# A change to a kernel

A Trainium2 kernel in raw Bass. Each change is traced through the code before it is run; then its result is given, and at the end why.

## The inputs

The reference program's inputs, by name, type and shape:

~~~text
L0_attn_query: float32 [4, 1024, 256]
L0_attn_w_q: float32 [256, 2048]
L0_attn_b_q: float32 [2048]
L0_attn_w_k: float32 [256, 2048]
L0_attn_b_k: float32 [2048]
L0_attn_w_v: float32 [256, 2048]
L0_attn_b_v: float32 [2048]
L0_attn_w_o: float32 [2048, 256]
L0_attn_b_o: float32 [256]
L0_ffn_W_router: float32 [256, 8]
L0_ffn_We_gate: float32 [8, 256, 176]
L0_ffn_We_up: float32 [8, 256, 176]
L0_ffn_We_down: float32 [8, 176, 256]
L0_ffn_Ws_gate: float32 [256, 352]
L0_ffn_Ws_up: float32 [256, 352]
L0_ffn_Ws_down: float32 [352, 256]
~~~

## The kernel

This version passes the check below. Parts that the changes do not touch are left out, as marked.

~~~python
from contextlib import ExitStack
import concourse.bass as bass
from concourse import mybir
F32 = mybir.dt.float32
F32R = mybir.dt.float32r
ALU = mybir.AluOpType
ACT = mybir.ActivationFunctionType
AX = mybir.AxisListType
P = 128
BANK = 512
def wait_alone(engine, passed, signal, count):
    engine.wait_ge(signal, count)
    if not isinstance(count, int):
        engine.sem_inc(passed, 1)
TENSOR_ORDER = (
    "s t t o0a t p s s t p s t p q1a k1a p t t p t s s p t p t s p v0 v1 t s v2 p p o0b",
    "q1b p t k1b t t p v3 o1a s t p s p s p s t t t q2a p p t t s s p t p o1b p s t t s p",
    "t p k2a q2b p p k2b",
)
BANKS = 4
TURN_BUFFERS = 3
SCALAR_LAG = {"x": 0, "q": 2.0, "k": 2.0, "v": 2.0, "score": 4.0, "turn": 1.5, "unit_end": 0.5}
VECTOR_LAG = {"x": 0, "q": 3.0, "k": 3.0, "v": 3.0, "o": 2.0, "score": 1.0, "inverse": 5.0, "turn": 2.5, "unit_end": 1.5}
def first_column(s):
    return min(max(s["kb"] - 4 * s["quad"], 0), 2) * P
def is_edge(s):
    return s["kb"] == 4 * s["quad"] + 3
def attention_schedule(refresh=False, first=False):
    count = {"slot_full": 0, "proj_low_done": 0, "exp_done": 0, "turn": 0, "unit": 0, "output_added": 0}
    def take(kind):
        count[kind] += 1
        return count[kind] - 1
    scored = [(h, g, i) for h in range(2) for g in range(2) for i in range(4)]
    units = [(1, 1), (0, 0), (0, 1), (1, 0)]
    blocks = [(u, kb) for u, (_, g) in enumerate(units) for kb in range(4 * g + 4)]
    first_turn = [blocks.index((u, 0)) for u in range(4)]
    steps, products = [], 0
    for word in " ".join(TENSOR_ORDER).split():
        if word == "s":
            row = take("exp_done")
            h, g, i = scored[row]
            s = dict(kind="score", head=h, quad=g, i=i, row=row, frees=("exp_done", row + 1))
        elif word in "tp":
            nth = take("turn") if word == "t" else products
            products += word == "p"
            u, kb = blocks[nth]
            h, g = units[u]
            s = dict(kind="turn" if word == "t" else "pv", head=h, quad=g, kb=kb, turn=nth, unit=u,
                     row=4 * u, last=kb == 4 * g + 3)
        else:
            s = dict(kind=word[0], head=int(word[1]) if word[0] in "qk" else 0,
                     part=int(word[1]) if word[0] == "v" else "ab".index(word[2]))
            if word[0] == "o":
                nth = take("output_added")
                s.update(j=nth, frees=("output_added", nth + 1))
            else:
                nth = take("proj_low_done")
                s.update(proj=nth, frees=("proj_low_done", nth + 1))
        if "frees" in s:
            s["full"] = take("slot_full")
        steps.append(dict(s, place=len(steps)))
    count["unit"] = len(units)
    used = [-BANKS + i for i in range(BANKS)]
    for s in steps:
        if "frees" in s:
            size = 2 if s["kind"] == "score" and s["quad"] == 1 else 1
            s["bank"] = min(range(0, BANKS, size), key=lambda k: max(used[k:k + size]))
            s["banks"] = size
            used[s["bank"]:s["bank"] + size] = [s["full"]] * size
    if refresh:
        at = next(k for k, s in enumerate(steps) if s["kind"] == "q" and s["head"] == 2)
        steps[at:at] = [dict(kind="x", c=c, bank=2 * c, banks=2, frees=("xt_low_done", c + 1), place=at) for c in range(2)]
    if first:
        steps = [s for s in steps if s["kind"] != "o" and s.get("unit") != 0]
        for k, s in enumerate(s for s in steps if "full" in s):
            s["full"] = k + count["output_added"]
    last = {}
    for lap in range(2):
        for s in steps:
            if "frees" in s:
                mine = range(s["bank"], s["bank"] + s["banks"])
                s["free"] = {}
                for k in mine:
                    if k in last:
                        (name, nth), of_lap = last[k]
                        nth -= count.get(name, 0) * (lap - of_lap)
                        s["free"][name] = max(s["free"].get(name, nth), nth)
                    last[k] = (s["frees"], lap)
    return steps, count
def engine_order(steps, lag):
    items, part = [], 0
    for k, s in enumerate(steps):
        part += (s["kind"] == "x") != (k > 0 and steps[k - 1]["kind"] == "x")
        kinds = [s["kind"]] + ["inverse"] * (s["kind"] == "score") + ["unit_end"] * (s["kind"] == "pv" and s["last"])
        items += [((part, s["place"] + lag[kind]), kind, s) for kind in kinds if kind in lag]
    return [item[1:] for item in sorted(items, key=lambda item: item[0])]
def layer(nc, query, w_q, b_q, w_k, b_k, w_v, b_v, w_o, b_o, w_router, we_gate, we_up, we_down,
          ws_gate, ws_up, ws_down, out):
    B, T, D = query.shape
    HD = P
    H = w_q.shape[1] // HD
    PAIRS = H // 2
    DC = D // P
    TB = T // P
    E, _, DE = we_gate.shape
    FT = E * DE + ws_gate.shape[1]
    NCH = (FT + P - 1) // P
    assert (D, TB, HD) == (2 * P, 8, P) and H % 2 == 0
    SCALE = float(HD) ** -0.5
    MASKED = -1e10 / SCALE
    STEPS, COUNT = attention_schedule()
    LAST_STEPS, _ = attention_schedule(refresh=True)
    FIRST_STEPS, _ = attention_schedule(first=True)
    SLOTS, ROWS, TURNS, UNITS, PROJ, OUTS = (
        COUNT[k] for k in ("slot_full", "exp_done", "turn", "unit", "proj_low_done", "output_added"))
    TAIL = [s for s in STEPS if s["kind"] in ("turn", "pv") and s["unit"] == 0]
    TAIL += [dict(s, full=k, bank=k, banks=1, free={"exp_done": 0, "proj_low_done": 0, "output_added": 0})
             for k, s in enumerate(s for s in STEPS if s["kind"] == "o")]
    TAIL = [dict(s, place=k) for k, s in enumerate(TAIL)]
    X_STEPS = [s for s in LAST_STEPS if s["kind"] == "x"]
    HEAD = [dict(s, head=0, full=OUTS - 4 + k, proj=k - 4, bank=k, banks=1, free={})
            for k, s in enumerate(s for s in STEPS if s["head"] == 2 and s["kind"] in "qk")]
    BEFORE = [dict(s, free={}) for s in X_STEPS] + HEAD
    def nth_full(kinds, head=None, steps=STEPS):
        return 1 + max(s["full"] for s in steps if s["kind"] in kinds and head in (None, s["head"]))
    def nth_proj(kind, head, part):
        return 1 + next(s["proj"] for s in STEPS
                        if "proj" in s and (s["kind"], s["head"], s["part"]) == (kind, head, part))
    ctx = ExitStack()
    with ctx:
        def sem(name):
            return ctx.enter_context(nc.semaphore(name))
        totals = {}
        def counted(name, total):
            s = sem(name)
            totals[name] = (s, total)
            return s
        def credit(engine, *names):
            left_out = sum(s["kind"] == "turn" and s["unit"] == 0 for s in STEPS)
            more = dict(slot_full=OUTS - len(HEAD), proj_high=-len(HEAD), proj_low_done=-len(HEAD),
                        w_high=-3, wv_ready=-1, wqk0_ready=-1, wqk1_ready=-1, output_added=OUTS,
                        turned=left_out, pv_done=left_out, turn_high=left_out, turn_low_done=left_out,
                        unit_high=1, unit_low_done=1)
            for name in names:
                s, total = totals[name]
                if total + more.get(name, 0) > 0:
                    engine.sem_inc(s, total + more.get(name, 0))
        slot_full = counted("slot_full", SLOTS)
        turned = counted("turned", TURNS)
        pv_done = counted("pv_done", TURNS)
        exp_done = counted("exp_done", ROWS)
        turn_high = counted("turn_high", TURNS)
        unit_high = counted("unit_high", UNITS)
        proj_high = counted("proj_high", PROJ)
        part_max = counted("part_max", ROWS)
        shift_ready = counted("shift_ready", ROWS)
        inverse_ready = counted("inverse_ready", ROWS)
        turn_low_done = counted("turn_low_done", TURNS)
        unit_low_done = counted("unit_low_done", UNITS)
        proj_low_done = counted("proj_low_done", PROJ)
        output_added = counted("output_added", OUTS)
        divided = counted("divided", ROWS)
        w_high = counted("w_high", 4)
        wv_ready = counted("wv_ready", 1)
        wqk_ready = [counted(f"wqk{h}_ready", 1) for h in range(2)]
        wo_ready = counted("wo_ready", 1)
        raw_qk = [sem(f"raw_qk{h}") for h in range(2)]
        raw_v = sem("raw_v")
        raw_o = sem("raw_o")
        xt_full = counted("xt_full", DC)
        xt_high = counted("xt_high", DC)
        xt_low_done = counted("xt_low_done", DC)
        x_staged = sem("x_staged")
        consts_in = sem("consts_in")
        bias_in = sem("bias_in")
        bias_turned = sem("bias_turned")
        stream_in = sem("stream_in")
        passed = sem("passed")
        ident_zero = sem("ident_zero")
        ident_ready = sem("ident_ready")
        free_event = {"proj_low_done": proj_low_done, "exp_done": exp_done, "output_added": output_added,
                      "xt_low_done": xt_low_done}
        def at(name, n, i):
            return n * totals[name][1] + totals[name][1] + i
        def head_at(n, i):
            if isinstance(n, int):
                return slice((2 * n + i + H) % H, (2 * n + i + H) % H + 1)
            return bass.ds((n * 2 + (i + H)) % H, 1)
        def stream_block(n):
            return (n - 1) // PAIRS * TB
        def sb(stack, name, shape, dt=F32):
            return stack.enter_context(nc.sbuf_tensor(name, shape, dt))
        stream = sb(ctx, "stream", [P, B * TB, D])
        x_stage = sb(ctx, "x_stage", [P, TB, D])
        ident = sb(ctx, "ident", [P, P])
        bo_rows = sb(ctx, "bo_rows", [P, D])
        raw_ffn = [sb(ctx, f"raw_ffn{i}", [P, max(FT, NCH // 2 * D)]) for i in range(3)]
        raw_ffn.append(x_stage[:].rearrange("p t d -> p (t d)"))
        ffn_in = [sem(f"ffn_in{i}") for i in range(4)]
        ffn_weights = (we_gate, we_up, we_down, ws_gate, ws_up, ws_down)
        with ExitStack() as st:
            maskneg = sb(st, "maskneg", [P, P])
            bias_cols = sb(st, "bias_cols", [P, 3, H])
            bias_rows = sb(st, "bias_rows", [3 * H, HD])
            xT = [sb(st, f"xT_{p}", [P, DC, T], F32R) for p in ("high", "low")]
            raw_wqk = [sb(st, f"raw_wqk{h}", [P, 2, DC, HD]) for h in range(2)]
            raw_wv = sb(st, "raw_wv", [P, DC, 2 * HD])
            raw_wo = sb(st, "raw_wo", [P, 2, D])
            wqk = [[sb(st, f"wqk{h}_{p}", [P, 2, DC, HD], F32R) for p in ("high", "low")] for h in range(2)]
            wv = [sb(st, f"wv_{p}", [P, DC, 2 * HD], F32R) for p in ("high", "low")]
            wo = [sb(st, f"wo_{p}", [P, 2, D], F32R) for p in ("high", "low")]
            qT = [[sb(st, f"qT{h}_{p}", [P, T], F32R) for p in ("high", "low")] for h in range(2)]
            kT = [[sb(st, f"kT{h}_{p}", [P, T], F32R) for p in ("high", "low")] for h in range(2)]
            v = [sb(st, f"v_{p}", [P, TB, 2 * HD], F32R) for p in ("high", "low")]
            probs = [sb(st, f"probs{g}", [P, 4, 4 * (g + 1) * P]) for g in range(2)]
            probsT = [[sb(st, f"probsT{i}_{p}", [P, 4 * P], F32R) for p in ("high", "low")] for i in range(TURN_BUFFERS)]
            edgeT = [sb(st, f"edgeT_{p}", [P, 2 * P], F32R) for p in ("high", "low")]
            headT = [sb(st, f"headT_{p}", [P, 2, T], F32R) for p in ("high", "low")]
# ... lines 219 to 222 left out
            banks = st.enter_context(nc.psum_tensor("banks", [P, BANKS * BANK], F32))
            turnP = [st.enter_context(nc.psum_tensor(f"turnP{i}", [P, BANK], F32)) for i in range(TURN_BUFFERS)]
            unitP = st.enter_context(nc.psum_tensor("unitP", [P, BANK], F32))
            def slot_of(s):
                return banks[:, s["bank"] * BANK:(s["bank"] + s["banks"]) * BANK]
            def turned_block(s):
                bank, lo = turnP[s["turn"] % TURN_BUFFERS], first_column(s)
                if is_edge(s):
                    return bank[:, 3 * P:], [t[:, P:] for t in edgeT], edgeT
                parts = [t[:, lo:] for t in probsT[s["turn"] % TURN_BUFFERS]]
                return bank[:, lo:], parts, parts
            def first_score(qi):
                return (qi + 1) * P % (2 * P) if qi >= 4 else 0
            def load_qk(sp, head, pair):
                for m, w in enumerate((w_q, w_k)):
                    sp.dma_start(raw_wqk[head][:, m],
                                 w.rearrange("(c p) n -> p c n", p=P)[:, :, bass.ds(pair * 2 * HD + head * HD, HD)]
                                 ).then_inc(raw_qk[head], 16)
            def load_v(sp, pair):
                sp.dma_start(raw_wv[:], w_v.rearrange("(c p) n -> p c n", p=P)[:, :, bass.ds(pair * 2 * HD, 2 * HD)]
                             ).then_inc(raw_v, 16)
            def load_x(sp, b):
                sp.dma_start(x_stage[:], query[bass.ds(b, 1)].rearrange("o (t p) d -> p (o t) d", p=P)
                             ).then_inc(x_staged, 16)
            with nc.Block() as block:
                @block.sync
                def _(sp):
                    load_x(sp, 0)
                    load_qk(sp, 0, 0)
                    for m, bias in enumerate((b_q, b_k, b_v)):
                        sp.dma_start(bias_rows[m * H:(m + 1) * H, :], bias.rearrange("(h d) -> h d", d=HD)).then_inc(bias_in, 16)
                @block.tensor
                def _(pe):
                    pe.wait_ge(bias_in, 3 * 16)
                    pe.wait_ge(ident_ready, 1)
                    pe.transpose(turnP[0][:, 0:3 * H], bias_rows[:], ident[0:3 * H, 0:3 * H]).then_inc(bias_turned, 1)
                    credit(pe, "slot_full", "turned", "pv_done", "xt_full")
                @block.scalar
                def _(act):
                    act.wait_ge(bias_turned, 1)
                    act.activation(bias_cols[:].rearrange("p m h -> p (m h)"), turnP[0][:, 0:3 * H], ACT.Copy)
                    credit(act, "exp_done", "turn_high", "unit_high", "proj_high", "xt_high")
                @block.gpsimd
                def _(pool):
                    pool.memset(ident[:], 0.0).then_inc(ident_zero, 1)
                    pool.memset(maskneg[:], 0.0).then_inc(ident_zero, 1)
                    pool.wait_ge(ident_zero, 2)
                    pool.affine_select(out=ident[:], in_=ident[:], compare_op=ALU.not_equal, fill=1.0, base=0,
                                       pattern=[[-1, P]], channel_multiplier=1).then_inc(ident_ready, 1)
                    pool.affine_select(out=maskneg[:], in_=maskneg[:], compare_op=ALU.is_ge, fill=MASKED, base=0,
                                       pattern=[[-1, P]], channel_multiplier=1).then_inc(ident_ready, 1)
                    for part in range(2):
                        pool.memset(edgeT[part][:].bitcast(F32), 0.0)
                    credit(pool, "divided", "w_high", "wo_ready")
                @block.vector
                def _(dve):
                    credit(dve, "part_max", "shift_ready", "inverse_ready", "turn_low_done", "unit_low_done",
                           "proj_low_done", "output_added", "xt_low_done")
# ... lines 281 to 288 left out
                    def loads(n, pair, after):
                        sp.wait_ge(wqk_ready[0], at("wqk0_ready", n, 0))
                        load_qk(sp, 0, after)
                        sp.wait_ge(wv_ready, at("wv_ready", n, 0))
                        load_v(sp, after)
                        sp.wait_ge(wo_ready, at("wo_ready", n, 0))
                        sp.dma_start(raw_wo[:], w_o.rearrange("(g h d) n -> d (g h) n", h=2, d=HD)[:, bass.ds(pair * 2, 2), :]
                                     ).then_inc(raw_o, 16)
                        sp.wait_ge(wqk_ready[1], at("wqk1_ready", n, 0))
                        load_qk(sp, 1, after)
# ... lines 299 to 315 left out
                    def three(dst, a, b, ra, rb, first, last):
                        for j, (x, y) in enumerate(((1, 0), (0, 0), (0, 1))):
                            made = pe.matmul(dst, a[x][ra], b[y][rb], start=first and j == 0, stop=last and j == 2)
                        return made
                    def wait_banks(n, s, batch):
                        for name, i in s["free"].items():
                            pe.wait_ge(free_event[name], at(name, batch if name == "xt_low_done" else n, i))
# ... lines 323 to 529 left out
                    def flat(t, dims):
                        return t[:].rearrange(f"p {dims} -> p ({dims})")
# ... lines 532 to 537 left out
                    def split(n, nth, piece, arrived, count):
                        parts, raw, ready = pieces[piece]
                        wait_alone(pool, passed, arrived, count)
                        pool.tensor_scalar(parts[0], raw, 1.0, 1.0, ALU.mult, ALU.mult).then_inc(w_high, 1)
                        pool.wait_ge(w_high, at("w_high", n, nth + 1))
                        pool.tensor_tensor(parts[1], raw, parts[0].bitcast(F32), ALU.subtract).then_inc(ready, 1)
                    def divide(n, head, quad):
                        for i in range(4):
                            row = 8 * head + 4 * quad + i
                            keys = (4 * quad + i + 1) * P
                            r = probs[quad][:, i, 0:keys]
                            wait_alone(pool, passed, inverse_ready, at("inverse_ready", n, row + 1))
                            pool.tensor_scalar(r, r, inverse[:, row:row + 1], 1.0, ALU.mult, ALU.mult).then_inc(divided, 1)
# ... lines 551 to 572 left out
def split_pieces(gate, up, down):
    FT, (_, NCH, D) = gate[0].shape[2], down[0].shape
    for w in (gate, up):
        for c in range(w[0].shape[1]):
            yield [(w, slice(0, P), c, 0, FT)]
    half, last = NCH // 2, NCH - 1
    yield [(down, slice(0, P), slice(0, half), 0, half * D)]
    yield [(down, slice(0, P), slice(half, last), 0, (last - half) * D),
           (down, slice(0, FT - last * P), last, (last - half) * D, NCH // 2 * D)]
def load_piece(sp, i, buf, signal, we_gate, we_up, we_down, ws_gate, ws_up, ws_down):
    E, D, DE = we_gate.shape
    DS = ws_gate.shape[1]
    ROUTED = E * DE
# ... lines 586 to 608 left out
def feed_forward(nc, passed, stream, ident, bo_rows, raw, w_in, w_router, weights, out):
    we_gate, we_up, we_down, ws_gate, ws_up, ws_down = weights
    E, D, DE = we_gate.shape
    DS = ws_gate.shape[1]
    DC = D // P
    ROUTED = E * DE
    RC = ROUTED // P
    FT = ROUTED + DS
    CHUNKS = [(c * P, min(P, FT - c * P)) for c in range((FT + P - 1) // P)]
    NCH = len(CHUNKS)
    TT = 4
    TILE = TT * P
    TILES = out.shape[0] * out.shape[1] // TILE
    EPS = 1e-5
    assert D == 2 * P and RC * P == ROUTED and NCH == 14 and E == 8 and TILES % 2 == 0
    SUM, STATS, NORM, TURN, LOGITS, PICK, MIX = 2, 3, 4, (5, 6), 7, (8, 9, 10, 11), 12
    with ExitStack() as st:
        def sb(name, shape, dt=F32):
            return st.enter_context(nc.sbuf_tensor(name, shape, dt))
        def sem(name):
            return st.enter_context(nc.semaphore(name))
# ... lines 630 to 655 left out
        gateP, upP, mixP, auxP = (st.enter_context(nc.psum_tensor(f"{name}P", [P, BANK], F32))
                                  for name in ("gate", "up", "mix", "aux"))
        yP = st.enter_context(nc.psum_tensor("yP", [P, TT, BANK], F32))
        logitP = auxP[:, 0:TT * 2 * E].rearrange("p (t e) -> p t e", e=2 * E)
        counts = {}
        def counted(name, n, before=0):
            counts[name] = (sem(f"tile_{name}"), n, before)
            return counts[name][0]
        def at(name, j, i):
            return j * counts[name][1] + (counts[name][2] + i)
        CHAIN = 20
# ... lines 667 to 700 left out
        def prepare_pe_turn(pe, t, p, c, waits=True):
            if c == 0:
                pe.wait_ge(normed, at("normed", t, 1))
                if waits:
                    pe.wait_ge(mix_kept, at("mix_kept", t, 0))
            else:
                pe.wait_ge(tok_low, at("tok_low", t, c))
            for b in range(TT):
                made = pe.transpose(auxP[:, b * P:(b + 1) * P], tok[p][:, b, c * P:(c + 1) * P], ident[:])
            made.then_inc(turned, 1)
        def prepare_pe_logits(pe, t, p):
            pe.wait_ge(tok_low, at("tok_low", t, DC))
            for b in range(TT):
                for c in range(DC):
                    for x in range(2):
                        made = pe.matmul(logitP[:, b, :], tokT[p][x][:, c, b * P:(b + 1) * P], router2[:, c, :],
                                         start=c == 0 and x == 0, stop=c == DC - 1 and x == 1)
            made.then_inc(logits_full, 1)
        def prepare_pe_mix(pe, t):
            pe.wait_ge(mixed, at("mixed", t, 1))
            for b in range(TT):
                made = pe.transpose(auxP[0:2 * E, b * P:(b + 1) * P], mix[:, b, :], ident[:])
            made.then_inc(mix_turned, 1)
        def prepare_act_high(act, t, p, c):
            act.wait_ge(turned, at("turned", t, c + 1))
            act.activation(tokT[p][0][:, c, :], auxP[:], ACT.Copy).then_inc(tok_high, 1)
        def prepare_act_exp(act, t):
            wait_alone(act, passed, exp_in, at("exp_in", t, 1))
            act.activation(score[:], score[:], ACT.Exp).then_inc(exp_out, 1)
        def prepare_dve_sum(dve, t, p):
            dve.tensor_tensor(tok[p][:], stream[:, bass.ds(t * TT, TT), :],
                              bo_rows[:].unsqueeze(1).to_broadcast([P, TT, D]), ALU.add).then_inc(tok_summed, 1)
        def prepare_dve_moments(dve, t, p):
            wait_alone(dve, passed, tok_summed, at("tok_summed", t, 1))
            for b in range(TT):
                made = dve.bn_stats(stats1[:, b, :], tok[p][:, b, :])
            made.then_inc(tok_stats, 1)
            wait_alone(dve, passed, tok_stats, at("tok_stats", t, 1))
            for b in range(TT):
                made = dve.bn_aggr(moments1[:, b, :], stats1[:, b, :])
            made.then_inc(tok_moments, 1)
        def prepare_dve_norm(dve, t, p):
            wait_alone(dve, passed, tok_rstd, at("tok_rstd", t, 1))
            for b in range(TT):
                made = dve.tensor_scalar(tok[p][:, b, :], tok[p][:, b, :], moments1[:, b, 0:1], rstd1[:, b:b + 1],
                                         ALU.subtract, ALU.mult)
            made.then_inc(normed, 1)
        def prepare_dve_low(dve, t, p, c):
            dve.wait_ge(tok_high, at("tok_high", t, c + 1))
            dve.tensor_tensor(tokT[p][1][:, c, :], auxP[:], tokT[p][0][:, c, :].bitcast(F32),
                              ALU.subtract).then_inc(tok_low, 1)
        def prepare_dve_pick(dve, t, part):
            def link(k, made):
                made.then_inc(chain, 1)
                wait_alone(dve, passed, chain, at("chain", t, k))
            def over_experts(a):
                return a[:].unsqueeze(2).to_broadcast([P, TT, E])
            def first_of_equal(k, dst, values):
                link(k, dve.tensor_tensor(dst[:], values[:], over_experts(best), ALU.is_equal))
                link(k + 1, dve.tensor_tensor(dst[:], dst[:], order[:].unsqueeze(1).to_broadcast([P, TT, E]), ALU.mult))
                link(k + 2, dve.reduce_max(best[:], dst[:], AX.X))
                link(k + 3, dve.tensor_tensor(dst[:], dst[:], over_experts(best), ALU.is_equal))
# ... lines 763 to 786 left out
        def prepare_dve_keep_mix(dve, t, p):
            dve.wait_ge(mix_turned, at("mix_turned", t, 1))
            dve.tensor_copy(mixT[p][:], auxP[0:2 * E, :]).then_inc(mix_kept, 1)
        def prepare_pool_rstd(pool, t):
            wait_alone(pool, passed, tok_moments, at("tok_moments", t, 1))
            pool.tensor_scalar(spread1[:], moments1[:, :, 1], EPS, 1.0, ALU.add, ALU.mult).then_inc(tok_spread, 1)
            pool.wait_ge(tok_spread, at("tok_spread", t, 1))
            pool.tensor_tensor(rstd1[:], spread1[:], minus_half[:], ALU.pow).then_inc(tok_rstd, 1)
        PIECES = list(split_pieces(gate, up, down))
        def raw_view(i, rows, cols, lo, hi):
            v = raw[i % 4][rows, lo:hi]
            return v.rearrange("p (c d) -> p c d", d=D) if isinstance(cols, slice) else v
        def tiles(engine, tile):
            tile(0, 0, True, False)
            with engine.Fori(0, (TILES - 2) // 2) as pair:
                tile(pair * 2 + 1, 1, False, False)
                tile(pair * 2 + 2, 0, False, False)
            tile(TILES - 1, 1, False, True)
        PIECES = list(split_pieces(gate, up, down))
        def raw_view(i, rows, cols, lo, hi):
            v = raw[i % 4][rows, lo:hi]
            return v.rearrange("p (c d) -> p c d", d=D) if isinstance(cols, slice) else v
        with nc.Block() as block:
            @block.sync
            def _(sp):
                sp.dma_start(router[:], w_router.rearrange("(c p) e -> p c e", p=P)).then_inc(consts, 16)
                for i in range(4, len(PIECES)):
                    sp.wait_ge(w_low, i - 3)
                    load_piece(sp, i, raw[i % 4], w_in[i % 4], *weights)
                flat = out.rearrange("b (t p) d -> p (b t) d", p=P)
                with sp.Fori(0, TILES) as j:
                    sp.wait_ge(result_done, at("result_done", j, 1))
                    sp.dma_start(flat[:, bass.ds(j * TT, TT), :], result).then_inc(stored, 16)
                sp.wait_ge(stored, at("stored", TILES, 0))
            @block.tensor
            def _(pe):
                def hidden(dst, w, c, p):
                    lo, m = CHUNKS[c]
                    for k in range(DC):
                        for i, (x, y) in enumerate(((1, 0), (0, 0), (0, 1))):
                            made = pe.matmul(dst[0:m], w[x][:, k, lo:lo + m], tokT[p][y][:, k, :],
                                             start=k == 0 and i == 0, stop=k == DC - 1 and i == 2)
                    return made
                def project_down(j, c):
                    m = CHUNKS[c][1]
                    pe.wait_ge(hid_low, at("hid_low", j, c + 1))
                    for t in range(TT):
                        for i, (x, y) in enumerate(((1, 0), (0, 0), (0, 1))):
                            made = pe.matmul(yP[:, t, 0:D], hid2[c % 2][x][0:m, t * P:(t + 1) * P], down[y][0:m, c, :],
                                             start=c == 0 and i == 0, stop=c == NCH - 1 and i == 2)
                    if c == NCH - 1:
                        made.then_inc(down_full, 1)
                PARTS_FOR = {0: 2, 1: 5, NCH // 2 + 1: 7}
# ... lines 840 to 882 left out
                def high(i):
                    dmas = [2, 2, 2, 2, 1, 2 + min(1, DS // P)]
                    act.wait_ge(w_in[i % 4], 16 * sum(dmas[i % 4:i + 1:4]))
                    for parts, rows, cols, lo, hi in PIECES[i]:
                        act.activation(parts[0][rows, cols, :], raw_view(i, rows, cols, lo, hi),
                                       ACT.Copy).then_inc(w_high, 1)
# ... lines 889 to 900 left out
                def tile(j, p, first, last):
                    for c in range(NCH):
                        m = CHUNKS[c][1]
                        act.wait_ge(gate_full, at("gate_full", j, c + 1))
                        act.activation(silu[c % 2][0:m], gateP[0:m], ACT.Silu).then_inc(silu_done, 1)
                        if c == LOGITS + 1 and not last:
                            prepare_act_exp(act, j + 1)
                        act.wait_ge(hid_done, at("hid_done", j, c + 1))
                        act.activation(hid2[c % 2][0][0:m], hid[c % 2][0:m], ACT.Copy).then_inc(hid_high, 1)
                        if not last:
                            if c in TURN:
                                prepare_act_high(act, j + 1, 1 - p, TURN.index(c))
# ... lines 913 to 915 left out
                def low(i):
                    before = sum(len(x) for x in PIECES[:i])
                    for k, (parts, rows, cols, lo, hi) in enumerate(PIECES[i]):
                        dve.wait_ge(w_high, before + k + 1)
                        dve.tensor_tensor(parts[1][rows, cols, :], raw_view(i, rows, cols, lo, hi),
                                          parts[0][rows, cols, :].bitcast(F32), ALU.subtract).then_inc(w_low, 1)
# ... lines 922 to 938 left out
                def add_tokens(j, p):
                    dve.wait_ge(down_full, at("down_full", j, 1))
                    dve.wait_ge(result_done, at("result_done", j, 0))
                    dve.tensor_tensor(summed, yP[:, :, 0:D], tok[p][:], ALU.add).then_inc(y_added, 1)
                def spread_of_sum(j):
                    wait_alone(dve, passed, y_added, at("y_added", j, 1))
                    for t in range(TT):
                        made = dve.bn_stats(stats2[:, t, :], summed[:, t, :])
                    made.then_inc(y_stats, 1)
                    wait_alone(dve, passed, y_stats, at("y_stats", j, 1))
                    for t in range(TT):
                        made = dve.bn_aggr(moments2[:, t, :], stats2[:, t, :])
                    made.then_inc(y_moments, 1)
# ... lines 952 to 1007 left out
                def finish(j):
                    wait_alone(pool, passed, y_moments, at("y_moments", j, 1))
                    pool.tensor_scalar(neg_mean[:], moments2[:, :, 0], -1.0, 1.0, ALU.mult, ALU.mult).then_inc(y_spread, 1)
                    pool.tensor_scalar(spread2[:], moments2[:, :, 1], EPS, 1.0, ALU.add, ALU.mult).then_inc(y_spread, 1)
                    pool.wait_ge(y_spread, at("y_spread", j, 2))
                    pool.tensor_tensor(rstd2[:], spread2[:], minus_half[:], ALU.pow).then_inc(y_rstd, 1)
                    pool.wait_ge(y_rstd, at("y_rstd", j, 1))
                    wait_alone(pool, passed, stored, at("stored", j, 0))
                    for t in range(TT):
                        made = pool.tensor_scalar(result[:, t, :], summed[:, t, :], neg_mean[:, t:t + 1], rstd2[:, t:t + 1],
                                                  ALU.add, ALU.mult)
                    made.then_inc(result_done, 1)
                def tile(j, p, first, last):
                    if not first:
                        finish(j - 1)
                    if not last:
                        prepare_pool_rstd(pool, j + 1)
                    else:
                        finish(j)
                tiles(pool, tile)
_INS = ["L0_attn_query", "L0_attn_w_q", "L0_attn_b_q", "L0_attn_w_k", "L0_attn_b_k", "L0_attn_w_v", "L0_attn_b_v",
        "L0_attn_w_o", "L0_attn_b_o", "L0_ffn_W_router", "L0_ffn_We_gate", "L0_ffn_We_up", "L0_ffn_We_down",
        "L0_ffn_Ws_gate", "L0_ffn_Ws_up", "L0_ffn_Ws_down"]
def kernel(**inputs):
# ... lines 1032 to 1037 left out
    for name in _INS:
        a = _np.ascontiguousarray(inputs[name])
        arrays[f"in_{name}"] = a
        args.append(nc.dram_tensor(f"in_{name}", a.shape, _mybir.dt.from_np(a.dtype), kind="ExternalInput").ap())
    shape = inputs["L0_attn_query"].shape
    res = nc.dram_tensor("out", shape, _mybir.dt.float32, kind="ExternalOutput")
# ... lines 1044 to 1047 left out
~~~

## The check

Each version is built for the chip and then run in the instruction-level simulator with its race detector on. The run must end, and the outputs must be finite and agree with the reference within bounds. A version can fail by a data race, a semaphore race, a deadlock, NaN or inf, wrong values, a read of memory that it has not written, or a refusal by the build. The simulator fills memory that was never written with NaN and refuses most reads of bytes that still belong to an earlier tile.

## Change 1, to the kernel above

~~~diff
--- before.py
+++ after.py
@@ -13,9 +13,9 @@
     if not isinstance(count, int):
         engine.sem_inc(passed, 1)
 TENSOR_ORDER = (
-    "s t t o0a t p s s t p s t p q1a k1a p t t p t s s p t p t s p v0 v1 t s v2 p p o0b",
-    "q1b p t k1b t t p v3 o1a s t p s p s p s t t t q2a p p t t s s p t p o1b p s t t s p",
-    "t p k2a q2b p p k2b",
+    "s t t t o0a p p s s t t s p p q1a k1a t t p p t t s s p p t t s v0 v1 p t s v2 p p o0b",
+    "q1b p k1b t t t v3 p o1a s t p s p s p s t t t q2a p p t t s s p p o1b t t s p t s",
+    "p k2a q2b p p k2b",
 )
 BANKS = 4
 TURN_BUFFERS = 3
~~~

### Trace

1. The diff has one hunk, which rewrites the three strings of `TENSOR_ORDER`. It alters the tensor queue's step order, and through `place` also `engine_order` for ScalarE and VectorE. Touched: `turnP`, `probsT`, `edgeT`, `unitP`, `headT`, the four `banks`, and waits on their semaphores. No shape, semaphore total or buffer size changes.

2. Are the counts kept? The new string has 16 `s`, 24 `t`, 24 `p`, 4 `o` and 12 projections, 80 words as before. `blocks` has 8+4+8+4 = 24 entries, so no index overruns.

3. Places, counted by hand, where t and p numbers are turn numbers: s0 0, t0–t2 1–3, o0a 4, p0 5, p1 6, t3 9, t4 10, s3 11, p7 25, v0 29, v1 30, p8 31, t11 32, s7 33, o0b 37, p11 39, t12 41, v3 44, p12 45, o1a 46, s11 54, t19 61, t20 62, s12 63, s13 64, p18 65, p19 66, o1b 67, t21 68, s15 73, p23 78, k2b 79.

4. Do slots move? The words that take a slot stand in the same relative order before and after: s0 o0a s1 s2 s3 q1a k1a s4 s5 s6 v0 v1 s7 v2 o0b q1b k1b v3 o1a s8–s11 q2a s12 s13 o1b s14 s15 k2a q2b k2b. `used` therefore gives the same banks and the same `free` events.

5. Can the three turn buffers be overrun? Turn n shares a buffer with n-3. First: t3 at 9 follows p0 at 5. Middle: t11 at 32 follows p8 at 31; t14 at 43 follows p11 at 39. Last: t23 at 72 follows p20 at 71. Each reuse comes after the earlier product. Edge turns 7, 11, 19 and 23 also follow the preceding edge product. That closes.

6. Does p8 come too early for v? p8 at 31 now follows v0 and v1 but precedes v2 at 34. Blocks kb 0 of quad 0 lie in v0, since one 512-column slot holds two 256-column blocks. v0 has ScalarE key 31 and VectorE key 32. Earlier ScalarE keys, such as t10 at 28.5, need no product after p7 at 25. The wait on v is in left-out lines, and nothing printed makes p8 need v2.

7. Are probabilities ready for each unit? t8 at 21 needs rows 0–3 (s3, exp key 15). t12 at 41 needs s7 (exp key 37, inverse 38). t20 at 62 needs s11 (exp 58, inverse 59). No item ahead of those keys needs a later tensor step.

8. Does `headT` stay intact until the output steps have read it? `headT` is a single [P, 2, T] pair. Four output steps of two token blocks each cover `TB` = 8, so o1a and o1b read quad 1 of the previous pair, both heads. Unit 2 is `(0, 1)`, head 0 quad 1, and its end overwrites that area. Its last product is p19. Before the change o1b stood at 66 and p19 at 67. Now p19 is at 66 and o1b at 67, so the overwrite is triggered ahead of the last reader.

9. Which keys follow? `SCALAR_LAG["unit_end"]` is 0.5, giving ScalarE 66.5; VectorE gets 67.5. The VectorE addition of o1b has key 69.

10. What does o1b wait for? Before s12, `used` is [23, 20, 21, 22], so s12 takes banks 2 and 3. s13 takes 0 and 1, leaving [25, 25, 24, 24], and o1b takes bank 2. Its `free` is `exp_done` 13, the exp of s12. That exp has ScalarE key 63+4 = 67, behind unit 2's end at 66.5. Earlier, s12 stood at 61, with exp at 65, ahead of the unit end at 67.5.

11. The consequence: a unit end that waits for o1b's read or addition blocks ScalarE at 66.5, so exp s12 never issues and o1b at 67 never gets its bank. That is a closed cycle. If the left-out unit-end lines hold no such wait and relied on tensor order, `headT` is overwritten before o1b reads it, and the VectorE low write is unordered with o1b. The deciding wait is not printed, but both branches fail.

12. The other pair: o0b at 37 precedes p11 at 39, so unit 1's end over quad 0 is still behind its reader. That one closes.

13. Forecast: the swap of p19 and o1b breaks the kernel on every lap that holds both. With a guard on `headT` the tensor queue and ScalarE wait on each other, which is the likelier first failure. Without one it is a race on `headT`, the close second.

Verdict before the run: it deadlocks (chance of passing: 6 in 100).

### Result

The version failed with a data race.

~~~text
RaceCondition: Single-core race (core 0)
READ(headT_low) without proper synchronization with prior op WRITE(headT_low) which is DVE instruction #217, but this READ is only synchronized with DVE instructions through #211.
Prior Instruction I-4897 : DVE TensorScalarPtr wait:S[unit_high]>=R[DVE_tmp_4894] out=[dt.float32r@headT_low_set+512:[[2048, 128], [1, 512]]] in=[dt.float32@unitP_set:[[512, 128], [1, 512]], dt.float32@bias_cols_set:R[DVE_tmp_4753][[48, 128], [1, 1]], dt.float32@headT_high_set+512:[[2048, 128], [1, 512]]] op0=AluOpType.add reverse0=False op1=AluOpType.subtract reverse1=False apply_transpose=False is_tensor_scalar_addr=False is_scalar_tensor_tensor=True is_tensor_tensor_scan=False negate_second_output=False  update:S[unit_low_done]++1
Current Instruction I-1132 :  PE Matmult wait:S[exp_done]>=R[PE_tmp_1129] out=[dt.float32@banks_set+1024:[[2048, 128], [1, 256]]] in=[dt.float32r@wo_high_set:[[512, 128], [1, 256]], dt.float32r@headT_low_set+768:[[2048, 128], [1, 128]]] start_tensor_calc=True stop_tensor_calc=False tile_size=(128, 128) tile_position=(0, 0) 
~~~

## Trying a fix

Step 8 found it: PE I-1132, o1b's first matmul, reads `headT_low` at 768 and waits on `exp_done`, which covers DVE only through #211, while I-4897, DVE #217, is unit 2's low write at 512. The repair must put `o1b` ahead of p19 again.

~~~diff
--- before.py
+++ after.py
@@ -15,5 +15,5 @@
 TENSOR_ORDER = (
     "s t t t o0a p p s s t t s p p q1a k1a t t p p t t s s p p t t s v0 v1 p t s v2 p p o0b",
-    "q1b p k1b t t t v3 p o1a s t p s p s p s t t t q2a p p t t s s p p o1b t t s p t s",
+    "q1b p k1b t t t v3 p o1a s t p s p s p s t t t q2a p p t t s s p o1b p t t s p t s",
     "p k2a q2b p p k2b",
 )
~~~

With o1b at 66 and p19 at 67, unit 2's end has keys 67.5 and 68.5, behind exp s12 at 67 and o1b's addition at 68. The end follows p19, hence o1b's reads. Counts and slot order stay. t22 at 69 still follows p19, and p20 at 71 follows the unit's end. The remaining risk is a second fault in the other regrouped turns and products, whose waits are partly left out; the printed orders close. Chance of passing: 88 in 100.

The patched version passed the check.

The pass confirms that `o1b` before p19 closes the reported race; the patched version was not run on a chip. It does not test the left-out waits singly, and the cure rests on one of them: the lines by which unit 2's end waits for p19 are not printed. The patch cures the fault: the overwrite again follows the last reader. It gives up only the change's "p p o1b" grouping and keeps the other regrouped turns and products. The printed order shows no other place to mend: `o0b` at 37 already precedes p11 at 39.

## Why change 1 failed

The rule: an overwrite must be ordered after the last reader. Where no wait on that reader, direct or through another engine, and no barrier does this, the step whose completion releases the overwrite must come after the reader in its queue. Before the change the tensor order, `o1b` then p19, protected `headT`. The unit end likely waits on `pv_done` from p19, and by the Trainium skill's tensor engine page matmuls complete in program order, so the read is then over. A chip would be harmed (not run): `o1b` would likely read new or half-written data.

The trace in hindsight. Steps 8 to 10 found the pair, the bank and the `exp_done` wait exactly. Step 13 and the verdict went wrong: "With a guard on `headT` the tensor queue and ScalarE wait on each other, which is the likelier first failure." It ranked a wait that no printed line contains above the branch that needs none. The printed lines showed only tensor order as protection. The message's write shows no wait but `unit_high`, and the run got as far as `o1b` after `exp_done`, so no guard blocked ScalarE.

Step 11's second branch is the actual failure. For the high half its "overwritten before `o1b` reads it" can be taken literally: the exp's increment follows the ScalarE unit end, so the `headT_high` half is likely already the new unit's when `o1b` reads, an ordered but wrong value (not run). The patched version has neither branch: `o1b` precedes p19, and the exp key 67 precedes the unit end at 67.5, so even a guard on `o1b`'s read would close no cycle.

To carry over. When a static tensor order is rearranged, check for each single-buffered tile that the last step reading the old contents still precedes the step whose completion releases the overwrite, or that the overwrite waits for that reader itself without closing a cycle. If no printed wait joins the two, forecast a race rather than a deadlock on a supposed guard.
